# Start-up of the attention loop: separate staging buffers for the first head's four query chunks, split over the Vector and GpSimd engines

A Trainium2 kernel in raw Bass, reviewed for correctness before it was run.

## The reference

~~~python
import numpy as np
import jax
import jax.numpy as jnp
def _softmax(x, axis=-1):
    return jax.nn.softmax(x, axis=axis)
def _gelu(x):
    return jax.nn.gelu(x, approximate=True)
def _silu(x):
    return jax.nn.silu(x)
def _sigmoid(x):
    return jax.nn.sigmoid(x)
def _layernorm(x, axis=-1, eps=1e-05):
    m = jnp.mean(x, axis=axis, keepdims=True)
    v = jnp.var(x, axis=axis, keepdims=True)
    return (x - m) / jnp.sqrt(v + eps)
def _scatter_add(tgt, idx, src, axis=0):
    return tgt.at[idx].add(src)
def _segment_sum(src, seg, n):
    return jax.ops.segment_sum(src, seg, n)
kernel_name = 'mk_adaln_d1_jaxref_r8_110d16'
def setup_inputs(seed: int=0):
    np.random.seed(seed)
    _w = jnp.asarray
    def _L0_attn_setup():
        import jax, jax.numpy as jnp
        import numpy as np
        H = 256
        NH = 16
        NOPE = 128
        ROPE = 64
        VD = 128
        QR = 128
        KVR = 64
        ROPE_BASE = 10000.0
        EPS = 1e-06
        def rmsnorm(x, scale):
            var = jnp.mean(jnp.square(x), axis=-1, keepdims=True)
            return x * jax.lax.rsqrt(var + EPS) * scale
        def rope_cos_sin(seq_len, dim, offset=0):
            half = dim // 2
            inv_freq = 1.0 / ROPE_BASE ** (jnp.arange(half, dtype=jnp.float32) * 2.0 / dim)
            pos = jnp.arange(offset, offset + seq_len, dtype=jnp.float32)
            ang = pos[:, None] * inv_freq[None, :]
            return (jnp.cos(ang), jnp.sin(ang))
        def apply_rope_single(x, cos, sin):
            x1 = x[..., ::2]
            x2 = x[..., 1::2]
            c = cos[None, None, :, :]
            s = sin[None, None, :, :]
            rotated = jnp.stack([x1 * c - x2 * s, x1 * s + x2 * c], axis=-1)
            return rotated.reshape(x.shape)
        key = jax.random.key(seed)
        ks = jax.random.split(key, 12)
        B, S = (2, 256)
        w = lambda k, shp: jax.random.normal(k, shp, dtype=jnp.float32) * 0.02
        return {'x': jax.random.normal(ks[0], (B, S, H), dtype=jnp.float32), 'W_cq': w(ks[1], (H, QR)), 'q_scale': jnp.ones((QR,), dtype=jnp.float32), 'W_dq_nope': w(ks[2], (QR, NH * NOPE)), 'W_dq_rope': w(ks[3], (QR, NH * ROPE)), 'W_ckv': w(ks[4], (H, KVR)), 'kv_scale': jnp.ones((KVR,), dtype=jnp.float32), 'W_dk_nope': w(ks[5], (KVR, NH * NOPE)), 'W_dv': w(ks[6], (KVR, NH * VD)), 'W_krope': w(ks[7], (H, ROPE)), 'W_o': w(ks[8], (NH * VD, H))}
    _L0_attn_in = _L0_attn_setup()
    def _L0_ffn_setup():
        import jax, jax.numpy as jnp
        import numpy as np
        DIM = 256
        HID = 704
        ZERO_POINT = 128.0
        def _qlinear(x, wq, scale):
            W = (wq.astype(jnp.float32) - ZERO_POINT) * scale[:, None]
            return jnp.einsum('bsd,hd->bsh', x, W)
        key = jax.random.key(seed)
        ks = jax.random.split(key, 7)
        B, S = (4, 256)
        sg = jax.random.uniform(ks[1], (HID,)) * (0.02 / np.sqrt(DIM)) + 0.0001
        su = jax.random.uniform(ks[3], (HID,)) * (0.02 / np.sqrt(DIM)) + 0.0001
        sd = jax.random.uniform(ks[5], (DIM,)) * (0.02 / np.sqrt(HID)) + 0.0001
        return {'x': jax.random.normal(ks[0], (B, S, DIM), dtype=jnp.float32), 'wq_gate': jax.random.randint(ks[2], (HID, DIM), 0, 32, dtype=jnp.int32), 's_gate': sg, 'wq_up': jax.random.randint(ks[4], (HID, DIM), 0, 32, dtype=jnp.int32), 's_up': su, 'wq_down': jax.random.randint(ks[6], (DIM, HID), 0, 32, dtype=jnp.int32), 's_down': sd}
    _L0_ffn_in = _L0_ffn_setup()
    _L0_c = _w((lambda *s: np.random.randn(*s).astype(np.float32) * 0.05)(1, 256))
    _L0_wmod = _w((lambda *s: np.random.randn(*s).astype(np.float32) * 0.05)(256, 6 * 256) * 256 ** (-0.5))
    _d = {'L0_attn_x': _L0_attn_in['x'], 'L0_attn_W_cq': _L0_attn_in['W_cq'], 'L0_attn_q_scale': _L0_attn_in['q_scale'], 'L0_attn_W_dq_nope': _L0_attn_in['W_dq_nope'], 'L0_attn_W_dq_rope': _L0_attn_in['W_dq_rope'], 'L0_attn_W_ckv': _L0_attn_in['W_ckv'], 'L0_attn_kv_scale': _L0_attn_in['kv_scale'], 'L0_attn_W_dk_nope': _L0_attn_in['W_dk_nope'], 'L0_attn_W_dv': _L0_attn_in['W_dv'], 'L0_attn_W_krope': _L0_attn_in['W_krope'], 'L0_attn_W_o': _L0_attn_in['W_o'], 'L0_ffn_wq_gate': _L0_ffn_in['wq_gate'], 'L0_ffn_s_gate': _L0_ffn_in['s_gate'], 'L0_ffn_wq_up': _L0_ffn_in['wq_up'], 'L0_ffn_s_up': _L0_ffn_in['s_up'], 'L0_ffn_wq_down': _L0_ffn_in['wq_down'], 'L0_ffn_s_down': _L0_ffn_in['s_down'], 'L0_c': _L0_c, 'L0_wmod': _L0_wmod}
    _x0 = _d['L0_attn_x']
    _d['L0_attn_x'] = jax.random.normal(jax.random.fold_in(jax.random.key(seed), 1), (1, 2048, 256), dtype=_x0.dtype)
    del _x0
    return _d
def reference(L0_attn_x, L0_attn_W_cq, L0_attn_q_scale, L0_attn_W_dq_nope, L0_attn_W_dq_rope, L0_attn_W_ckv, L0_attn_kv_scale, L0_attn_W_dk_nope, L0_attn_W_dv, L0_attn_W_krope, L0_attn_W_o, L0_ffn_wq_gate, L0_ffn_s_gate, L0_ffn_wq_up, L0_ffn_s_up, L0_ffn_wq_down, L0_ffn_s_down, L0_c, L0_wmod):
    def _L0_attn_ref(x, W_cq, q_scale, W_dq_nope, W_dq_rope, W_ckv, kv_scale, W_dk_nope, W_dv, W_krope, W_o):
        import jax, jax.numpy as jnp
        import numpy as np
        H = 256
        NH = 16
        NOPE = 128
        ROPE = 64
        VD = 128
        QR = 128
        KVR = 64
        ROPE_BASE = 10000.0
        EPS = 1e-06
        def rmsnorm(x, scale):
            var = jnp.mean(jnp.square(x), axis=-1, keepdims=True)
            return x * jax.lax.rsqrt(var + EPS) * scale
        def rope_cos_sin(seq_len, dim, offset=0):
            half = dim // 2
            inv_freq = 1.0 / ROPE_BASE ** (jnp.arange(half, dtype=jnp.float32) * 2.0 / dim)
            pos = jnp.arange(offset, offset + seq_len, dtype=jnp.float32)
            ang = pos[:, None] * inv_freq[None, :]
            return (jnp.cos(ang), jnp.sin(ang))
        def apply_rope_single(x, cos, sin):
            x1 = x[..., ::2]
            x2 = x[..., 1::2]
            c = cos[None, None, :, :]
            s = sin[None, None, :, :]
            rotated = jnp.stack([x1 * c - x2 * s, x1 * s + x2 * c], axis=-1)
            return rotated.reshape(x.shape)
        B, S, _ = x.shape
        norm_q = rmsnorm(x @ W_cq, q_scale)
        q_nope = (norm_q @ W_dq_nope).reshape(B, S, NH, NOPE)
        q_rope = (norm_q @ W_dq_rope).reshape(B, S, NH, ROPE)
        norm_kv = rmsnorm(x @ W_ckv, kv_scale)
        k_nope = (norm_kv @ W_dk_nope).reshape(B, S, NH, NOPE)
        value = (norm_kv @ W_dv).reshape(B, S, NH, VD)
        k_rope = (x @ W_krope).reshape(B, S, 1, ROPE)
        q_nope = q_nope.transpose(0, 2, 1, 3)
        q_rope = q_rope.transpose(0, 2, 1, 3)
        k_nope = k_nope.transpose(0, 2, 1, 3)
        k_rope = k_rope.transpose(0, 2, 1, 3)
        value = value.transpose(0, 2, 1, 3)
        cos, sin = rope_cos_sin(S, ROPE, offset=0)
        q_rope = apply_rope_single(q_rope, cos, sin)
        k_rope = apply_rope_single(k_rope, cos, sin) / NH
        full_head_dim = NOPE + ROPE
        query = jnp.concatenate([q_nope, q_rope], axis=-1)
        key = jnp.concatenate([k_nope, jnp.broadcast_to(k_rope, k_nope.shape[:-1] + (ROPE,))], axis=-1)
        scale = 1.0 / jnp.sqrt(jnp.asarray(full_head_dim, dtype=x.dtype))
        scores = jnp.einsum('bhqd,bhkd->bhqk', query, key) * scale
        causal = jnp.tril(jnp.ones((S, S), dtype=jnp.bool_))
        scores = jnp.where(causal[None, None, :, :], scores, -1000000000.0)
        attn = jax.nn.softmax(scores, axis=-1)
        out = jnp.einsum('bhqk,bhkd->bhqd', attn, value)
        out = out.transpose(0, 2, 1, 3).reshape(B, S, NH * VD)
        return out @ W_o
    def _L0_ffn_ref(x, wq_gate, s_gate, wq_up, s_up, wq_down, s_down):
        import jax, jax.numpy as jnp
        import numpy as np
        DIM = 256
        HID = 704
        ZERO_POINT = 128.0
        def _qlinear(x, wq, scale):
            W = (wq.astype(jnp.float32) - ZERO_POINT) * scale[:, None]
            return jnp.einsum('bsd,hd->bsh', x, W)
        gate = _qlinear(x, wq_gate, s_gate)
        gate = jax.nn.silu(gate)
        up = _qlinear(x, wq_up, s_up)
        return _qlinear(gate * up, wq_down, s_down)
    x = L0_attn_x
    mod = (_silu(L0_c) @ L0_wmod).reshape(L0_c.shape[0], 6, 1, -1)
    sa, ca, ga, sb, cb, gb = (mod[:, 0], mod[:, 1], mod[:, 2], mod[:, 3], mod[:, 4], mod[:, 5])
    ga = (2 * (ga >= 0) - 1) * jnp.maximum(jnp.abs(ga), 0.25)
    gb = (2 * (gb >= 0) - 1) * jnp.maximum(jnp.abs(gb), 0.25)
    h = _layernorm(x, axis=-1) * (1 + ca) + sa
    x = x + ga * _L0_attn_ref(h, L0_attn_W_cq, L0_attn_q_scale, L0_attn_W_dq_nope, L0_attn_W_dq_rope, L0_attn_W_ckv, L0_attn_kv_scale, L0_attn_W_dk_nope, L0_attn_W_dv, L0_attn_W_krope, L0_attn_W_o)
    h = _layernorm(x, axis=-1) * (1 + cb) + sb
    x = x + gb * _L0_ffn_ref(h, L0_ffn_wq_gate, L0_ffn_s_gate, L0_ffn_wq_up, L0_ffn_s_up, L0_ffn_wq_down, L0_ffn_s_down)
    return x
_drawn_inputs = setup_inputs
def setup_inputs(seed=0):
    import zlib
    import numpy as np
    out = dict(_drawn_inputs(seed))
    spreads = {'L0_attn_q_scale': (1.0, 0.6), 'L0_attn_kv_scale': (1.0, 0.6)}
    factors = {'L0_attn_W_cq': 8.0,
     'L0_attn_W_dq_nope': 8.0,
     'L0_attn_W_dq_rope': 8.0,
     'L0_attn_W_ckv': 8.0,
     'L0_attn_W_dk_nope': 8.0,
     'L0_attn_W_dv': 8.0,
     'L0_attn_W_krope': 8.0,
     'L0_attn_W_o': 8.0,
     'L0_ffn_s_gate': 8.0,
     'L0_ffn_s_up': 8.0,
     'L0_ffn_s_down': 8.0,
     'L0_c': 8.0,
     'L0_wmod': 8.0}
    for name, (base, spread) in spreads.items():
        noise = np.random.default_rng([zlib.crc32(name.encode()), seed]).standard_normal(out[name].shape)
        drawn = base * np.exp(spread * noise) if base else spread * noise
        out[name] = jnp.asarray(drawn.astype(out[name].dtype))
    for name, factor in factors.items():
        out[name] = (out[name] * factor).astype(out[name].dtype)
    return out
~~~

## The kernel before

This version passed the check below.

Parts that the change does not touch are left out, as marked.

~~~python
from contextlib import ExitStack
import numpy as np
import concourse.bass as bass
from concourse import mybir
F32 = mybir.dt.float32
F32R = mybir.dt.float32r
BF16 = mybir.dt.bfloat16
F16 = mybir.dt.float16
I32 = mybir.dt.int32
ALU = mybir.AluOpType
ACT = mybir.ActivationFunctionType
AX_X = mybir.AxisListType.X
P = 128
S = 2048
D = 256
DF = D // P
NH = 16
NOPE, ROPE, VD = 128, 64, 128
QR, KVR = 128, 64
HALF = ROPE // 2
HID, HIDP = 704, 768
HT = HIDP // P
ZERO_POINT = 128.0
NT = S // P
CH = 512
NC = S // CH
TPC = CH // P
RMS_EPS, LN_EPS = 1e-6, 1e-5
SCORE_SCALE = float((NOPE + ROPE) ** -0.5)
MASKED = -1e30
PSCALE = 1024.0
UNITS = [(i * P + P + CH - 1) // CH for i in range(NT)]
FIRST = [sum(UNITS[:i]) for i in range(NT)]
NU = sum(UNITS)
TILE_OF = [i for i in range(NT) for _ in range(UNITS[i])]
SBANKS = 5
WBANKS = 3
LEAD_S = 6
LEAD_E = 3
assert NU % SBANKS == 0
START = 6
QP_AFTER = {11: 0, 25: 1, 33: 2, 41: 3}
DVE_CHUNKS = 2
PV_BEFORE = {7: 0, 20: 1, 31: 2, 42: 3}
SUMS_EARLY, SUMS_LATE = NU - LEAD_S, NU
# ... lines 46 to 54 left out
MULTI = multi_before(NU - 1)
# ... lines 56 to 64 left out
USES = bank_order()
BANK = {use: n % WBANKS for n, use in enumerate(USES)}
BEFORE = {use: USES[n - WBANKS] for n, use in enumerate(USES) if n >= WBANKS}
assert (NU + 2 * NC) % WBANKS == 0
assert all(USES[-k] == ("t", START + NU - k) for k in range(1, WBANKS + 1))
def adaln_block(nc, x, w_cq, q_scale, w_qn, w_qr, w_ckv, kv_scale, w_kn, w_v, w_kr, w_o,
                wq_gate, s_gate, wq_up, s_up, wq_down, s_down, cond, w_mod,
                ident_in, mask_in, cos_q, sin_q, cos_k, sin_k, out):
    rl_dram = nc.dram_tensor("rl_scratch", [S], F32).ap()
    ot_dram = nc.dram_tensor("ot_scratch", [NH * KVR, S], F32).ap()
    with ExitStack() as whole:
        def alloc(ctx, name, shape, dt):
            return ctx.enter_context(nc.sbuf_tensor(name, shape, dt))
        def sem(name, ctx=whole):
            return ctx.enter_context(nc.semaphore(name))
# ... lines 80 to 85 left out
        SA, CA, GA, SB, CB, GB = (mod[:, 2 * k:2 * k + 2] for k in range(6))
# ... lines 87 to 106 left out
def prepare(nc, g, alloc):
# ... lines 108 to 111 left out
    SA, CA = g["SA"], g["CA"]
    k_hi, k_lo, nq_hi, nq_lo, vals = (g[k] for k in ("k_hi", "k_lo", "nq_hi", "nq_lo", "vals"))
    wq_hi, wq_lo, lsum = g["wq_hi"], g["wq_lo"], g["lsum"]
    with ExitStack() as ctx:
        def sb(name, shape, dt=F32):
            return alloc(ctx, name, shape, dt)
        def sem(name):
            return ctx.enter_context(nc.semaphore(name))
# ... lines 120 to 152 left out
        banks = [ctx.enter_context(nc.psum_tensor(f"prep{b}", [P, CH], F32)) for b in range(8)]
# ... lines 154 to 166 left out
        freed = [sem(f"freed{b}") for b in range(8)]
        dve_chain, act_chain = sem("dve_chain"), sem("act_chain")
        s_small, s_wqk, s_wx, s_wm, s_tab = sem("s_small"), sem("s_wqk"), sem("s_wx"), sem("s_wm"), sem("s_tab")
        s_x = [sem(f"s_x{c}") for c in range(NC)]
# ... lines 171 to 183 left out
        def bank(job):
            return banks[index[job] % 8]
        def job_done(eng, job):
            eng.wait_ge(pe_done, index[job] + 1)
        def taken(eng, job):
            eng.wait_ge(freed[index[job] % 8], index[job] // 8 + 1)
        class Order:
            def __init__(self, eng, chain):
                self.eng, self.chain, self.count, self.last = eng, chain, {}, None
            def did(self, ins, signal=None):
                s = signal if signal is not None else self.chain
                self.count[id(s)] = self.count.get(id(s), 0) + 1
                ins.then_inc(s, 1)
                self.last = (s, self.count[id(s)])
            def own(self):
                self.eng.wait_ge(*self.last)
        def free(ins, job):
            ins.then_inc(freed[index[job] % 8], 1)
# ... lines 202 to 216 left out
        @block.gpsimd
        def _(pool):
            pool.dma_start(wkn[:, :, :], w_kn.rearrange("r (h n) -> r h n", h=NH)).then_inc(s_wqk, 16)
            pool.dma_start(wqn[:, :, :], w_qn.rearrange("r (h n) -> r h n", h=NH)).then_inc(s_wqk, 16)
            pool.dma_start(wqr[:, :, :, :], w_qr.rearrange("r (h i e) -> r h i e", h=NH, e=2)).then_inc(s_wqk, 16)
            pool.dma_start(wx[:, :, 0:QR], w_cq.rearrange("(k p) n -> p k n", p=P)).then_inc(s_wx, 16)
            pool.dma_start(wx[:, :, QR:QR + KVR], w_ckv.rearrange("(k p) n -> p k n", p=P)).then_inc(s_wx, 16)
            pool.dma_start(wkr[:, :, :], w_kr.rearrange("(k p) n -> p k n", p=P)).then_inc(s_wx, 16)
            pool.dma_start(ck[:, :, :], cos_k.rearrange("(t p) i -> p t i", p=P)).then_inc(s_tab, 16)
            pool.dma_start(sk[:, :, :], sin_k.rearrange("(t p) i -> p t i", p=P)).then_inc(s_tab, 16)
        @block.vector
        def _(dve):
            o = Order(dve, dve_chain)
            did, own = o.did, o.own
            dve.memset(eps[:, 0:1], LN_EPS).then_inc(g["pv_done"], 2)
# ... lines 232 to 237 left out
            did(dve.tensor_copy(maskb[:, :], mk32[:, :]), consts_ready)
            did(dve.tensor_scalar(qs[:, :], qs[:, :], SCORE_SCALE, None, ALU.mult))
            dve.wait_ge(s_wqk, 48)
            did(dve.tensor_scalar(wkn[:, :, :], wkn[:, :, :], kvs[:, 0:1], None, ALU.mult), wkn_ready)
            for c in range(NC):
                dve.wait_ge(s_x[c], 16)
# ... lines 244 to 258 left out
            for t in range(NT):
                did(dve.tensor_scalar(xn[:, t, :], xs[:, t, :], mv[:, t, 0:1], rstd[:, t:t + 1],
                                      ALU.subtract, ALU.mult), xn_ready if t % TPC == TPC - 1 else None)
            job_done(dve, ("mod", 0))
            free(dve.tensor_copy(mod[:, :], bank(("mod", 0))[:, 0:12]), ("mod", 0))
            taken(dve, ("mod", 0))
            gates = mod[:, :].rearrange("p (s k f) -> p s k f", s=2, k=3)[:, :, 2, :]
            sign, size = gt[:, :, 0:2], gt[:, :, 2:4]
            did(dve.tensor_scalar(sign, gates, 0.0, 2.0, ALU.is_ge, ALU.mult))
            did(dve.tensor_scalar(size, gates, -1.0, None, ALU.mult))
            own()
            did(dve.tensor_scalar(sign, sign, -1.0, None, ALU.add))
            did(dve.tensor_tensor(size, gates, size, ALU.max))
            own()
            did(dve.tensor_scalar(size, size, 0.25, None, ALU.max))
            for base in (2, 8):
                did(dve.tensor_scalar(mod[:, base:base + 2], mod[:, base:base + 2], 1.0, None, ALU.add))
            own()
            did(dve.tensor_tensor(gates, sign, size, ALU.mult), mod_ready)
            for c in range(NC):
                if c >= 2:
                    job_done(dve, ("z", c - 2, 1))
                for f in range(DF):
                    taken(dve, ("xT", c, f))
                    did(dve.tensor_copy(h_hi[:, c % 2, f, :], h32[:, c % 2, f, :]))
                    own()
                    did(dve.tensor_tensor(h_lo[:, c % 2, f, :], h32[:, c % 2, f, :],
                                          h_hi[:, c % 2, f, :].bitcast(F32), ALU.subtract), h_split)
                if c == 0:
                    for k in range(2):
                        job_done(dve, ("A", k))
                        free(dve.tensor_scalar(wqa[:, 8 * k:8 * k + 8, 0:KVR],
                                               bank(("A", k))[:, :].rearrange("p (h j) -> p h j", h=8),
                                               qs[:, 0:1], None, ALU.mult), ("A", k))
                    for e in range(2):
                        did(dve.tensor_scalar(wqa[:, :, KVR + HALF * e:KVR + HALF * e + HALF], wqr[:, :, :, e],
                                              qs[:, 0:1], None, ALU.mult))
                    for k in range(2):
                        taken(dve, ("A", k))
                    own()
                    did(dve.tensor_copy(wq_hi[:, 0:NH, :], wqa[:, :, :]))
# ... lines 300 to 302 left out
            for c in range(NC):
                for k in range(2):
                    taken(dve, ("z", c, k))
            did(dve.tensor_tensor(sq[:, :, :], z[:, :, 0:QR], z[:, :, 0:QR], ALU.mult))
            own()
# ... lines 308 to 312 left out
            own()
            did(dve.tensor_scalar(ss[:, 0, :], ss[:, 0, :], 1.0 / QR, None, ALU.mult))
            did(dve.tensor_scalar(ss[:, 1, :], ss[:, 1, :], 1.0 / KVR, None, ALU.mult), ss_ready)
            dve.wait_ge(s_tab, 32)
            even, odd = z[:, :, QR + KVR:QR + KVR + HALF], z[:, :, QR + KVR + HALF:D]
# ... lines 318 to 325 left out
            for t in range(NT):
                did(dve.tensor_scalar(nqn[:, t, :], z[:, t, 0:QR], rz[:, 0, t:t + 1], None, ALU.mult))
                did(dve.tensor_scalar(kk[:, t, 0:KVR], z[:, t, QR:QR + KVR], rz[:, 1, t:t + 1], None, ALU.mult),
                    nk_ready if t % TPC == TPC - 1 else None)
            own()
            did(dve.tensor_copy(vals[:, :, 0:KVR], kk[:, :, 0:KVR]))
# ... lines 332 to 340 left out
        def _(act):
            act.wait_ge(s_small, 16 * 6)
            act.activation(sc[:, :], cs[:, :], ACT.Silu).then_inc(silu_ready, 1)
            for k in range(4):
                job_done(act, ("wqT", k))
                free(act.activation(wqT[:, 4 * k:4 * k + 4, :].rearrange("p h n -> p (h n)"),
                                    bank(("wqT", k))[:, :], ACT.Copy), ("wqT", k))
            for k in range(2):
                job_done(act, ("wkT", k))
                free(act.activation(wkT[:, 8 * k:8 * k + 8, :].rearrange("p h n -> p (h n)"),
                                    bank(("wkT", k))[:, :], ACT.Copy), ("wkT", k))
            act.wait_ge(var_ready, NT)
            act.activation(sd[:, :], mv[:, :, 1], ACT.Sqrt, bias=eps[:, 0:1]).then_inc(sd_ready, 1)
            act.wait_ge(mod_ready, 1)
            def take_z(c):
                for k in range(2):
                    job_done(act, ("z", c, k))
                    t = c * TPC + 2 * k
                    free(act.activation(z[:, t:t + 2, :].rearrange("p t n -> p (t n)"), bank(("z", c, k))[:, :],
                                        ACT.Copy), ("z", c, k))
            for c in range(NC):
                for f in range(DF):
# ... lines 363 to 373 left out
            for c in range(NC):
                for kind, hi in (("nT", nq_hi), ("kT", k_hi)):
                    job_done(act, (kind, c))
                    act.activation(hi[:, c * CH:(c + 1) * CH], bank((kind, c))[:, :], ACT.Copy).then_inc(hi_ready, 1)
        @block.tensor
        def _(pe):
            pe.wait_ge(s_small, 16 * 6)
            for n, job in enumerate(jobs):
# ... lines 382 to 399 left out
                elif kind == "A":
                    if job[1] == 0:
                        for k in range(2):
                            taken(pe, ("wkT", k))
                        for k in range(4):
                            taken(pe, ("wqT", k))
                    for k in range(8):
                        h = 8 * job[1] + k
# ... lines 408 to 430 left out
def attend(nc, g, alloc):
# ... lines 432 to 436 left out
    with ExitStack() as ctx:
        def sb(name, shape, dt=F32):
            return alloc(ctx, name, shape, dt)
        def sem(name):
            return ctx.enter_context(nc.semaphore(name))
        wh_hi = sb("wh_hi", [P, P], F32R)
        wh_lo = sb("wh_lo", [P, P], F32R)
        q_hi = sb("q_hi", [P, S], F32R)
        q_lo = sb("q_lo", [P, S], F32R)
        y = sb("y", [P, CH])
        yc = sb("yc", [P, CH])
        ys = sb("ys", [P, CH])
        zeros = sb("zeros", [P, CH])
        rb, on = cosr[0:KVR, :], sinr[0:KVR, :]
        oraw = sb("oraw", [KVR, S])
        tmp = sb("tmp", [KVR, CH])
        prob = sb("prob", [P, SBANKS, CH])
        pt = [[sb(f"pt{b}{part}", [P, n, CH], F16) for part in ("hi", "lo")] for b, n in ((0, 12), (1, 16))]
        mx = sb("mx", [P, NT, 4])
        nm = sb("nm", [P, NT])
        l = sb("l", [P, NT])
        rl = sb("rl", [P, 32])
        rlT = sb("rlT", [P, 32])
        sbank = [ctx.enter_context(nc.psum_tensor(f"scores{b}", [P, CH], F32)) for b in range(SBANKS)]
        wbank = [ctx.enter_context(nc.psum_tensor(f"work{b}", [P, CH], F32)) for b in range(WBANKS)]
        wh_ready = sem("wh_ready")
        qp_done = sem("qp_done")
        q_taken = sem("q_taken")
        q_ready = sem("q_ready")
        pool_chain, dve_chain = sem("pool_chain"), sem("dve_chain2")
        scored = sem("scored")
        unit_max = sem("unit_max")
        max_ready = sem("max_ready")
        exp_done = sem("exp_done")
        turned = sem("turned")
        hi_ready = sem("pthi_ready")
        lo_ready = sem("ptlo_ready")
        tmp_ready = sem("tmp_ready")
        l_chain = sem("l_chain")
        rl_ready = sem("rl_ready")
        rl_stored = sem("rl_stored")
        rb_loaded = sem("rb_loaded")
        ot_stored = sem("ot_stored")
        def after(h, per_head, k):
            return h * per_head + k
        def transposed(v, part):
            i, n = TILE_OF[v % NU], width(v) // P
            j0, r = (v % NU - FIRST[i]) * TPC, i % TPC
            return pt[(i // TPC) % 2][part][:, j0:j0 + n, r * P:(r + 1) * P]
        def turned_bank(v):
            return wbank[BANK[("t", v)]][:, 0:width(v)].rearrange("p (j q) -> p j q", q=P)
        def parts(eng, chain, c, taken, base):
            cols = slice(c * CH, (c + 1) * CH)
            rot, e, o = slice(KVR, P), slice(KVR, KVR + HALF), slice(KVR + HALF, P)
            eng.wait_ge(q_taken, taken)
            eng.tensor_tensor(yc[rot, :], y[rot, :], cosr[rot, cols], ALU.mult).then_inc(chain, 1)
            eng.wait_ge(chain, base + 1)
            eng.tensor_tensor(ys[e, :], y[o, :], sinr[o, cols], ALU.mult).then_inc(chain, 1)
            eng.wait_ge(chain, base + 2)
            eng.tensor_tensor(ys[o, :], y[e, :], sinr[e, cols], ALU.mult).then_inc(chain, 1)
            eng.wait_ge(chain, base + 3)
            eng.tensor_tensor(y[rot, :], yc[rot, :], ys[rot, :], ALU.add).then_inc(chain, 1)
            eng.wait_ge(chain, base + 4)
            eng.tensor_tensor(q_hi[:, cols], y[:, :], zeros[:, :], ALU.add).then_inc(chain, 1)
            eng.wait_ge(chain, base + 5)
            eng.tensor_tensor(q_lo[:, cols], y[:, :], q_hi[:, cols].bitcast(F32), ALU.subtract).then_inc(q_ready, 1)
        def outputs(c):
            return wbank[BANK[("o", c)]]
        ident_in = g["ident_in"]
        block = ctx.enter_context(nc.Block())
        @block.tensor
        def _(pe):
            def bank_free(h, use):
                kind, n = BEFORE[use]
                if kind == "t":
                    pe.wait_ge(lo_ready, after(h, NU, n + 1))
                elif kind == "q":
                    pe.wait_ge(q_taken, after(h, NC, NC + n + 1))
                else:
                    pe.wait_ge(o_taken, after(h, NC, 1 + n + 1))
            def project(b, c):
                cols = slice(c * CH, (c + 1) * CH)
                pe.matmul(b[:, :], wh_hi[:, :], nq_hi[:, cols], start=True, stop=False)
                pe.matmul(b[:, :], wh_hi[:, :], nq_lo[:, cols], start=False, stop=False)
                pe.matmul(b[:, :], wh_lo[:, :], nq_hi[:, cols], start=False, stop=True).then_inc(qp_done, 1)
            def score(h, v):
                u, n = v % NU, width(v)
                i = TILE_OF[u]
                if starts_chunk(v):
                    pe.wait_ge(q_ready, after(h, NC, chunk_of(v) + 1))
                if v >= SBANKS:
                    pe.wait_ge(exp_done, after(h, NU, v - SBANKS + 1))
                b, k0 = sbank[u % SBANKS], (u - FIRST[i]) * CH
                q, k = slice(i * P, (i + 1) * P), slice(k0, k0 + n)
                pe.matmul(b[:, 0:n], q_hi[:, q], k_hi[:, k], start=True, stop=False)
                pe.matmul(b[:, 0:n], q_hi[:, q], k_lo[:, k], start=False, stop=False)
                if u == FIRST[i] + UNITS[i] - 1:
                    pe.matmul(b[:, n - P:n], identb[:, :], maskb[:, :], start=False, stop=False)
                pe.matmul(b[:, 0:n], q_lo[:, q], k_hi[:, k], start=False, stop=True).then_inc(scored, 1)
            def values(h, c):
                last = FIRST[TPC * c + 3] + UNITS[TPC * c + 3] - 1
                pe.wait_ge(lo_ready, after(h, NU, last + 1))
                bank_free(h, ("o", c))
                for j in range(TPC * (c + 1)):
                    q0 = max(0, j - TPC * c) * P
                    for part in range(2):
                        ins = pe.matmul(outputs(c)[:, q0:CH], vals[:, j, :], pt[c % 2][part][:, j, q0:CH],
                                        start=(j == 0 and part == 0), stop=(j == TPC * c + TPC - 1 and part == 1))
                ins.then_inc(pv_done, 1)
            def step(h, v):
                if v >= START and v in PV_BEFORE:
                    values(h, PV_BEFORE[v])
                bank_free(h, ("t", v))
                for k in range(width(v) // P):
                    ins = pe.transpose(wbank[BANK[("t", v)]][:, k * P:(k + 1) * P],
                                       prob[:, v % SBANKS, k * P:(k + 1) * P], ident[:, :])
                ins.then_inc(turned, 1)
                score(h, v + LEAD_S)
                if v >= START and v in QP_AFTER:
                    c = QP_AFTER[v]
                    if c == 0:
                        pe.wait_ge(wh_ready, after(h, 1, 2))
                    bank_free(h, ("q", c))
                    project(wbank[BANK[("q", c)]], c)
            pe.wait_ge(wh_ready, 1)
            for c in range(NC):
                if c >= WBANKS:
                    pe.wait_ge(q_taken, c - WBANKS + 1)
                project(wbank[c % WBANKS], c)
            for v in range(LEAD_S):
                score(0, v)
# ... lines 568 to 570 left out
                for v in range(START, START + NU):
                    step(h, v)
        @block.vector
        def _(dve):
            def maximum(h, v):
                i, n = TILE_OF[v % NU], width(v)
                k, b = v % NU - FIRST[i], sbank[v % SBANKS][:, 0:n]
                dve.wait_ge(scored, after(h, NU, v + 1))
                if UNITS[i] == 1:
                    dve.tensor_reduce(nm[:, i:i + 1], b, AX_X, ALU.max, negate=True).then_inc(max_ready, 1)
                    return
                dve.tensor_reduce(mx[:, i, k:k + 1], b, AX_X, ALU.max).then_inc(unit_max, 1)
                if k == UNITS[i] - 1:
                    dve.wait_ge(unit_max, after(h, MULTI, multi_before(v)))
                    dve.tensor_reduce(nm[:, i:i + 1], mx[:, i, 0:UNITS[i]], AX_X, ALU.max,
                                      negate=True).then_inc(max_ready, 1)
            def low_parts(h, v):
                dve.wait_ge(hi_ready, after(h, NU, v + 1))
                dve.scalar_tensor_tensor(out=transposed(v, 1), in0=turned_bank(v), scalar=PSCALE,
                                         in1=transposed(v, 0), op0=ALU.mult, op1=ALU.subtract).then_inc(lo_ready, 1)
            def take_outputs(h, c):
                dve.wait_ge(on_ready, after(h, NC, c + 1))
                dve.wait_ge(tmp_ready, after(h, NC, c + 1))
                dve.scalar_tensor_tensor(out=oraw[:, c * CH:(c + 1) * CH], in0=outputs(c)[0:KVR, :], scalar=1.0 / PSCALE,
                                         in1=tmp[:, :], op0=ALU.mult, op1=ALU.add).then_inc(o_taken, 1)
            def step(h, v):
                if v == SUMS_EARLY:
                    dve.wait_ge(exp_done, after(h, NU, FIRST[12]))
                    dve.tensor_reduce(l[:, 0:12], lsum[:, 0:12, :], AX_X, ALU.add).then_inc(l_chain, 1)
                maximum(h, v + LEAD_S)
                low_parts(h, v)
                if v == SUMS_LATE:
                    dve.wait_ge(exp_done, after(h, NU, NU))
                    dve.tensor_reduce(l[:, 12:NT], lsum[:, 12:NT, :], AX_X, ALU.add).then_inc(l_chain, 1)
                    dve.wait_ge(l_chain, after(h, 3, 3))
                    dve.reciprocal(rl[:, 0:NT], l[:, :]).then_inc(l_chain, 1)
                    dve.wait_ge(l_chain, after(h, 3, 4))
                    dve.wait_ge(ot_stored, after(h, 16, 16))
                    dve.transpose(rlT[:, :], rl[:, :]).then_inc(rl_ready, 1)
                if v >= START and v in PV_BEFORE:
                    take_outputs(h, PV_BEFORE[v])
            dve.memset(rl[:, :], 0.0).then_inc(l_chain, 1)
            dve.wait_ge(s_rot, 32)
            dve.wait_ge(pool_chain, 2)
            for c in range(DVE_CHUNKS):
                parts(dve, dve_chain, c, c + 1, 5 * c)
            for v in range(LEAD_S):
                maximum(0, v)
            for v in range(START):
                step(0, v)
            with dve.Fori(0, NH) as h:
                for v in range(START, START + NU):
                    step(h, v)
        @block.scalar
        def _(act):
            def take_query(b, before):
                act.wait_ge(qp_done, before + 1)
                if not (isinstance(before, int) and before == 0):
                    act.wait_ge(q_ready, before)
                act.activation(y[:, :], b[:, :], ACT.Copy).then_inc(q_taken, 1)
            def exponentials(h, v):
                i, n = TILE_OF[v % NU], width(v)
                k = v % NU - FIRST[i]
                if k == 0:
                    act.wait_ge(max_ready, after(h, NT, i + 1 + NT * (v // NU)))
                act.activation(prob[:, v % SBANKS, 0:n], sbank[v % SBANKS][:, 0:n], ACT.Exp, bias=nm[:, i:i + 1],
                               accum_out=lsum[:, i, k:k + 1]).then_inc(exp_done, 1)
            def low_rows(h, c):
                act.wait_ge(pv_done, after(h, NC, 2 + c + 1))
                act.wait_ge(o_taken, after(h, NC, 1 + c))
                act.activation(tmp[:, :], outputs(c)[KVR:P, :], ACT.Copy, scale=1.0 / PSCALE).then_inc(tmp_ready, 1)
            def step(h, v):
                act.wait_ge(turned, after(h, NU, v + 1))
                if starts_chunk(v):
                    act.wait_ge(pv_done, after(h, NC, chunk_of(v) + 1))
                act.activation(transposed(v, 0), turned_bank(v), ACT.Copy, scale=PSCALE).then_inc(hi_ready, 1)
                if v >= START and v in QP_AFTER:
                    c = QP_AFTER[v]
                    take_query(wbank[BANK[("q", c)]], after(h, NC, NC + c))
                if v >= START and v in PV_BEFORE:
                    low_rows(h, PV_BEFORE[v])
                exponentials(h, v + LEAD_E)
            for c in range(NC):
                take_query(wbank[c % WBANKS], c)
            for v in range(LEAD_E):
                exponentials(0, v)
            for v in range(START):
                step(0, v)
            with act.Fori(0, NH) as h:
                for v in range(START, START + NU):
                    step(h, v)
        @block.gpsimd
        def _(pool):
            def load_weights(h):
                pool.tensor_copy(wh_hi[:, :], wq_hi[:, h, :]).then_inc(pool_chain, 1)
                pool.tensor_copy(wh_lo[:, :], wq_lo[:, h, :]).then_inc(wh_ready, 1)
            chain = 5 * NC + 1
            load_weights(0)
            pool.memset(zeros[:, :], 0.0).then_inc(pool_chain, 1)
            pool.wait_ge(s_rot, 32)
            for c in range(DVE_CHUNKS, NC):
                parts(pool, pool_chain, c, c + 1, 2 + 5 * (c - DVE_CHUNKS))
            load_weights(1)
            with pool.Fori(0, NH) as h:
                for c in range(NC):
                    parts(pool, pool_chain, c, after(h, NC, NC + c + 1),
                          after(h, chain, 3 + 5 * (NC - DVE_CHUNKS) + 5 * c))
                load_weights(h + 2)
                pool.wait_ge(rb_loaded, after(h, 16, 16))
                for c in range(NC):
                    cols = slice(c * CH, (c + 1) * CH)
                    pool.wait_ge(o_taken, after(h, NC, 1 + c + 1))
                    pool.tensor_tensor(on[:, cols], oraw[:, cols], rb[:, cols], ALU.mult).then_inc(on_ready, 1)
        @block.sync
        def _(sp):
            sp.dma_start(rlT[:, :], ident_in[:, 0:32]).then_inc(ot_stored, 16)
            with sp.Fori(0, NH) as h:
                row = sp.snap(h * KVR)
                sp.wait_ge(rl_ready, after(h, 1, 1))
                for a in range(4):
                    sp.dma_start(rl_dram.rearrange("(t p) -> t p", p=P)[:, 32 * a:32 * a + 32],
                                 rlT[32 * a:32 * a + NT, :]).then_inc(rl_stored, 16)
                sp.wait_ge(rl_stored, after(h, 64, 64))
                sp.wait_ge(ot_stored, after(h, 16, 16))
                sp.dma_start(rb, rl_dram.rearrange("(a s) -> a s", a=1).to_broadcast([KVR, S])).then_inc(rb_loaded, 16)
                sp.wait_ge(on_ready, after(h, NC, 2 * NC))
                sp.dma_start(ot_dram[bass.ds(row, KVR), :], on).then_inc(ot_stored, 16)
            sp.wait_ge(ot_stored, 16 * (NH + 1))
def finish(nc, g, alloc):
    with ExitStack() as ctx:
        def sb(name, shape, dt=F32):
            return alloc(ctx, name, shape, dt)
        g["b_hi"] = sb("b_hi", [P, NH // 2, D], F32R)
        g["b_lo"] = sb("b_lo", [P, NH // 2, D], F32R)
        g["gu_hi"] = sb("gu_hi", [P, 2, DF, HIDP], F32R)
        g["gu_lo"] = sb("gu_lo", [P, 2, DF, HIDP], F32R)
        g["dn_hi"] = sb("dn_hi", [P, HT, D], F32R)
        g["dn_lo"] = sb("dn_lo", [P, HT, D], F32R)
        last_weights(nc, g, alloc)
        last_layers(nc, g, alloc)
def last_weights(nc, g, alloc):
    w_v, w_o, ident, kvs = g["w_v"], g["w_o"], g["ident"], g["kvs"]
    b_hi, b_lo, gu_hi, gu_lo, dn_hi, dn_lo = (g[k] for k in ("b_hi", "b_lo", "gu_hi", "gu_lo", "dn_hi", "dn_lo"))
    full = HID // P
    rest = HID - full * P
    with ExitStack() as ctx:
        def sb(name, shape, dt=F32):
            return alloc(ctx, name, shape, dt)
        def sem(name):
            return ctx.enter_context(nc.semaphore(name))
# ... lines 721 to 729 left out
        banks = [ctx.enter_context(nc.psum_tensor(f"lw{b}", [P, CH], F32)) for b in range(8)]
# ... lines 731 to 744 left out
        hi_done = sem("lw_hi")
        taken = sem("lw_taken")
        vt_taken = sem("vt_taken")
        wv_ready = sem("wv_ready")
# ... lines 749 to 758 left out
        @block.gpsimd
        def _(pool):
            pool.dma_start(wdi[:, :, :], g["wq_down"].rearrange("(f p) n -> p f n", p=P)).then_inc(s_d, 16)
            for f in range(DF):
                pool.dma_start(sdn[:, f:f + 1], g["s_down"][f * P:(f + 1) * P].rearrange("(p a) -> p a", a=1)).then_inc(s_d, 16)
            for a, s in enumerate((g["s_gate"], g["s_up"])):
                for m in range(full):
                    pool.dma_start(sg[:, a, m:m + 1], s[m * P:(m + 1) * P].rearrange("(p a) -> p a", a=1)).then_inc(s_sg, 16)
                pool.dma_start(sg[0:rest, a, full:full + 1], s[full * P:HID].rearrange("(p a) -> p a", a=1)).then_inc(s_sg, 16)
        @block.vector
        def _(dve):
            dve.memset(wg[:, :, full, :], 0.0).then_inc(zeroed, 1)
            dve.memset(wd[:, :, HID:HIDP], 0.0).then_inc(zeroed, 1)
            dve.wait_ge(s_v, 16)
            dve.tensor_scalar(wv[:, :, :], wv[:, :, :], kvs[:, 0:1], None, ALU.mult).then_inc(wv_ready, 1)
            dve.wait_ge(s_i, 64)
            dve.wait_ge(s_sg, 16 * 2 * HT)
# ... lines 776 to 785 left out
            for n, job in enumerate(jobs):
# ... lines 787 to 789 left out
                dve.wait_ge(hi_done, n - 1)
                dve.tensor_tensor(lo, banks[n % 8][:, 0:hi.shape[-1]], hi.bitcast(F32), ALU.subtract).then_inc(taken, 1)
        @block.scalar
        def _(act):
            for n, job in enumerate(jobs):
                act.wait_ge(pe_done, n + 1)
                if job[0] == "vT":
                    act.activation(wvT[:, 8 * n:8 * n + 8, :].rearrange("p h n -> p (h n)"), banks[n][:, :],
                                   ACT.Copy).then_inc(vt_taken, 1)
                else:
                    hi = dest[job][0]
                    act.activation(hi, banks[n % 8][:, 0:hi.shape[-1]], ACT.Copy).then_inc(hi_done, 1)
        @block.tensor
        def _(pe):
            for n, job in enumerate(jobs):
# ... lines 805 to 807 left out
                elif n >= 10:
                    pe.wait_ge(taken, n - 9)
                if job[0] == "vT":
                    pe.wait_ge(wv_ready, 1)
# ... lines 812 to 833 left out
def last_layers(nc, g, alloc):
    x, out, ot_dram, ident, eps = g["x"], g["out"], g["ot_dram"], g["ident"], g["eps"]
    GA, SB, CB, GB = g["GA"], g["SB"], g["CB"], g["GB"]
    b_hi, b_lo, gu_hi, gu_lo, dn_hi, dn_lo = (g[k] for k in ("b_hi", "b_lo", "gu_hi", "gu_lo", "dn_hi", "dn_lo"))
    NP = NH // 2
    events = [("X", 0), ("T", 0)]
    for c in range(NC):
        for m in range(HT):
            events.append(("GU", c, m))
            if m == 1 and c:
                events.append(("O", c - 1))
            if m == 2 and c + 1 < NC:
                events.append(("X", c + 1))
            if m == 3 and c + 1 < NC:
                events.append(("T", c + 1))
            if m:
# ... lines 850 to 852 left out
    with ExitStack() as ctx:
        def sb(name, shape, dt=F32):
            return alloc(ctx, name, shape, dt)
        def sem(name):
            return ctx.enter_context(nc.semaphore(name))
# ... lines 858 to 864 left out
        banks = [ctx.enter_context(nc.psum_tensor(f"ll{b}", [P, CH], F32)) for b in range(8)]
# ... lines 866 to 870 left out
        with nc.Block() as block:
# ... lines 872 to 879 left out
            def _(act):
                act.dma_start(xs[:, :, :], x.rearrange("a (t p) d -> p (a t) d", p=P)).then_inc(s_x, 16)
                for c in range(NC):
# ... lines 883 to 885 left out
                    for f in range(DF):
                        act.activation(yT[:, c % 2, f, :], banks[2 * (c % 2) + f][:, :], ACT.Copy,
                                       scale=GA[:, f:f + 1]).then_inc(y_ready, 1)
                act.wait_ge(mv_ready, NT)
# ... lines 890 to 921 left out
            def _(pe):
# ... lines 923 to 931 left out
                for c in range(NC):
                    if c >= 2:
                        pe.wait_ge(y_ready, 2 * (c - 1))
                    for a in range(NP):
                        pe.wait_ge(o_split, NP * c + a + 1)
                        for q, (w, o) in enumerate(((b_hi, o_hi), (b_hi, o_lo), (b_lo, o_hi))):
                            for f in range(DF):
                                last = pe.matmul(banks[2 * (c % 2) + f][:, :], w[:, a, f * P:(f + 1) * P], o[:, a, :],
                                                 start=(a == 0 and q == 0), stop=(a == NP - 1 and q == 2))
                        last.then_inc(pair_used, 1)
                    if c:
# ... lines 943 to 957 left out
        with nc.Block() as block:
# ... lines 959 to 1010 left out
            def _(act):
                for e in events:
# ... lines 1013 to 1020 left out
                    elif kind == "GU":
# ... lines 1022 to 1025 left out
                        act.activation(sl[:, n % 2, :], banks[2 * (n % 2)][:, :], ACT.Silu).then_inc(silu_done, 1)
                    elif kind == "DN" and e[2] == HT - 1:
                        act.wait_ge(dn_done, HT * (c + 1))
                        if c:
                            act.wait_ge(o_turned, 2 * c)
                        for f in range(DF):
                            act.activation(fT[:, f, :], banks[6 + f][:, :], ACT.Copy, scale=GB[:, f:f + 1]).then_inc(f_taken, 1)
            @block.tensor
            def _(pe):
                for at, e in enumerate(events):
# ... lines 1036 to 1071 left out
                    elif kind == "DN":
                        n = HT * c + e[2]
                        pe.wait_ge(a_split, n + 1)
                        if e[2] == 0 and c:
                            pe.wait_ge(f_taken, 2 * c)
                        for f in range(DF):
                            cols = slice(f * P, (f + 1) * P)
                            for q, (w, a) in enumerate(((dn_hi, a_hi), (dn_hi, a_lo), (dn_lo, a_hi))):
                                last = pe.matmul(banks[6 + f][:, :], w[:, e[2], cols], a[:, n % 2, :],
                                                 start=(e[2] == 0 and q == 0), stop=(e[2] == HT - 1 and q == 2))
                        last.then_inc(dn_done, 1)
_INS = ["L0_attn_x", "L0_attn_W_cq", "L0_attn_q_scale", "L0_attn_W_dq_nope", "L0_attn_W_dq_rope", "L0_attn_W_ckv",
# ... lines 1084 to 1086 left out
def shape_constants():
    f = np.float32
    inv = (f(1.0) / np.power(f(10000.0), np.arange(HALF, dtype=f) * f(2.0) / f(ROPE))).astype(f)
    ang = np.arange(S, dtype=f)[:, None] * inv[None, :]
    cos, sin = np.cos(ang).astype(f), np.sin(ang).astype(f)
    return {
# ... lines 1093 to 1099 left out
def kernel(**inputs):
# ... lines 1101 to 1105 left out
    for name, a in given.items():
        arrays[f"in_{name}_dram"] = a
        args.append(nc.dram_tensor(f"in_{name}_dram", a.shape, mybir.dt.from_np(a.dtype), kind="ExternalInput").ap())
    out = nc.dram_tensor("out_dram", (1, S, D), F32, kind="ExternalOutput").ap()
# ... lines 1110 to 1113 left out
~~~

## The change

Before the head loop starts, the four projected query chunks of head 0 used to go through one staging tile `y`, so each PSUM evacuation waited for the previous chunk to be rotated and split. The new version gives every first-head chunk its own staging area. Three of them, and GpSimd's two rotation temporaries, are parked as float32 views in slots of `pt[0]` that the attention loop does not fill until query chunk 2. ScalarE can then empty all four projections back to back while VectorE rotates chunks 0 and 1 and GpSimd rotates chunks 2 and 3 at the same time. A wait on `q_ready` keeps the chunks' completion counts in order.

~~~diff
--- before.py
+++ after.py
@@ -484,9 +484,12 @@
             j0, r = (v % NU - FIRST[i]) * TPC, i % TPC
             return pt[(i // TPC) % 2][part][:, j0:j0 + n, r * P:(r + 1) * P]
         def turned_bank(v):
             return wbank[BANK[("t", v)]][:, 0:width(v)].rearrange("p (j q) -> p j q", q=P)
-        def parts(eng, chain, c, taken, base):
+        parked = [pt[0][part][:, TPC:12, :].rearrange("p (k e) n -> p k (e n)", e=2).bitcast(F32)
+                  for part in range(2)]
+        first_y = [y] + [parked[0][:, k, :] for k in range(3)]
+        def parts(eng, chain, c, taken, base, y=y, yc=yc, ys=ys, before=None):
             cols = slice(c * CH, (c + 1) * CH)
             rot, e, o = slice(KVR, P), slice(KVR, KVR + HALF), slice(KVR + HALF, P)
             eng.wait_ge(q_taken, taken)
             eng.tensor_tensor(yc[rot, :], y[rot, :], cosr[rot, cols], ALU.mult).then_inc(chain, 1)
@@ -498,8 +501,10 @@
             eng.tensor_tensor(y[rot, :], yc[rot, :], ys[rot, :], ALU.add).then_inc(chain, 1)
             eng.wait_ge(chain, base + 4)
             eng.tensor_tensor(q_hi[:, cols], y[:, :], zeros[:, :], ALU.add).then_inc(chain, 1)
             eng.wait_ge(chain, base + 5)
+            if before is not None:
+                eng.wait_ge(q_ready, before)
             eng.tensor_tensor(q_lo[:, cols], y[:, :], q_hi[:, cols].bitcast(F32), ALU.subtract).then_inc(q_ready, 1)
         def outputs(c):
             return wbank[BANK[("o", c)]]
         ident_in = g["ident_in"]
@@ -612,9 +617,9 @@
             dve.memset(rl[:, :], 0.0).then_inc(l_chain, 1)
             dve.wait_ge(s_rot, 32)
             dve.wait_ge(pool_chain, 2)
             for c in range(DVE_CHUNKS):
-                parts(dve, dve_chain, c, c + 1, 5 * c)
+                parts(dve, dve_chain, c, c + 1, 5 * c, first_y[c])
             for v in range(LEAD_S):
                 maximum(0, v)
             for v in range(START):
                 step(0, v)
@@ -622,13 +627,8 @@
                 for v in range(START, START + NU):
                     step(h, v)
         @block.scalar
         def _(act):
-            def take_query(b, before):
-                act.wait_ge(qp_done, before + 1)
-                if not (isinstance(before, int) and before == 0):
-                    act.wait_ge(q_ready, before)
-                act.activation(y[:, :], b[:, :], ACT.Copy).then_inc(q_taken, 1)
             def exponentials(h, v):
                 i, n = TILE_OF[v % NU], width(v)
                 k = v % NU - FIRST[i]
                 if k == 0:
@@ -645,14 +645,17 @@
                     act.wait_ge(pv_done, after(h, NC, chunk_of(v) + 1))
                 act.activation(transposed(v, 0), turned_bank(v), ACT.Copy, scale=PSCALE).then_inc(hi_ready, 1)
                 if v >= START and v in QP_AFTER:
                     c = QP_AFTER[v]
-                    take_query(wbank[BANK[("q", c)]], after(h, NC, NC + c))
+                    act.wait_ge(qp_done, after(h, NC, NC + c + 1))
+                    act.wait_ge(q_ready, after(h, NC, NC + c))
+                    act.activation(y[:, :], wbank[BANK[("q", c)]][:, :], ACT.Copy).then_inc(q_taken, 1)
                 if v >= START and v in PV_BEFORE:
                     low_rows(h, PV_BEFORE[v])
                 exponentials(h, v + LEAD_E)
             for c in range(NC):
-                take_query(wbank[c % WBANKS], c)
+                act.wait_ge(qp_done, c + 1)
+                act.activation(first_y[c][:, :], wbank[c % WBANKS][:, :], ACT.Copy).then_inc(q_taken, 1)
             for v in range(LEAD_E):
                 exponentials(0, v)
             for v in range(START):
                 step(0, v)
@@ -668,9 +671,10 @@
             load_weights(0)
             pool.memset(zeros[:, :], 0.0).then_inc(pool_chain, 1)
             pool.wait_ge(s_rot, 32)
             for c in range(DVE_CHUNKS, NC):
-                parts(pool, pool_chain, c, c + 1, 2 + 5 * (c - DVE_CHUNKS))
+                parts(pool, pool_chain, c, c + 1, 2 + 5 * (c - DVE_CHUNKS), first_y[c],
+                      parked[1][:, 0, :], parked[1][:, 1, :], c)
             load_weights(1)
             with pool.Fori(0, NH) as h:
                 for c in range(NC):
                     parts(pool, pool_chain, c, after(h, NC, NC + c + 1),
~~~

## The check

The check is the build for the chip, then a run in the instruction-level simulator with its race detector on. The run must end, and the outputs must be finite and agree with the reference within bounds. The ways it can end:

A. it passes
B. a data race: two accesses to the same memory (SBUF, PSUM or DRAM) that nothing orders, a PSUM bank conflict among them
C. a semaphore race: a wait that different increments can meet, or an increment or clear that is not ordered with a wait and can change what the wait sees
D. deadlock or hang: instructions wait on each other for ever, whether the build finds the cycle, the simulator stops, or the run times out
E. NaN or inf turns up in an output or on the way
F. wrong values: finite, but they differ from the reference by more than the check allows
G. a read of memory that was never written or still holds another tile's data, or an access out of bounds
H. the build refuses the kernel: no space, an operand or instruction that the hardware rules do not allow, or a check of the builder such as low-precision accumulation
I. the chip stops the program with an error

## The review, before the run

**Parked memory against its later owner.** This is the riskiest place.
- `pt[0][part][:, TPC:12, :]` is [128, 8, 512] F16. After the rearrange and bitcast it is [128, 4, 512] F32, so `parked[.][:, k, :]` covers j slots 4+2k and 5+2k.
- `first_y[1..3]` takes slots 4–9 of the hi tile. GpSimd's `yc` and `ys` take slots 4–7 of the lo tile.
- UNITS is 1,1,1,1,2,2,2,2,3,3,3,3,4,4,4,4, so FIRST[8]=12 and NU=40.
- Query chunk 0 writes only slots 0–3 of `pt[0]`. Units 4–11 go to `pt[1]`, and unit 12 writes slots 0–3.
- The first write to slots 4 and up is therefore v=13. ScalarE has already passed v=11, where `QP_AFTER` makes it run `act.wait_ge(q_ready, after(h, NC, NC + c))`, which is 4 for h=0, c=0.
- The fourth increment comes from GpSimd's `q_lo` for chunk 3, so every parked read has completed.
- VectorE's lo write at v=13 waits for `hi_ready` 14, which inherits that order.
- `values(h, 0)` at v=7 reads slots 0–3 only. The read of slots 4–11 at v=31 sees only bytes that `transposed` rewrote.

**`q_ready` with two producers.**
- VectorE makes increments 1 and 2 in program order.
- GpSimd passes `before=c`, so its chunk 2 `q_lo` waits for 2 and its chunk 3 `q_lo` waits for 3.
- The count is therefore 1, 2, 3, 4 for chunks 0 to 3. PE's `wait_ge(q_ready, chunk_of(v) + 1)` cannot be met by the wrong chunk.
- In the loop GpSimd is the only producer, and it starts after `q_taken` 5, which follows `q_ready` 4.

**`q_taken`, `qp_done` and the work banks.**
- ScalarE alone increments `q_taken`, in order. It waits for `qp_done` c+1 each time.
- PE projects chunk 3 into `wbank[0]` only after `q_taken` 1.
- Later bank reuse waits on `q_taken`, which still means that the PSUM read is done. Dropping the prologue's `q_ready` waits does not weaken it.

**Default `y`, `yc`, `ys`.**
- VectorE uses `y` for chunk 0 only, and `yc`/`ys` for chunks 0 and 1. Its own `chain` waits through base+5 separate the reuse.
- GpSimd's parked temporaries are reused for chunk 3 after its base+4 wait for chunk 2.
- ScalarE next writes `y` at v=11, behind `q_ready` 4. GpSimd next writes `yc` behind `q_taken` 5.
- The default arguments bind the outer tiles, and the loop call keeps them.

**Chain counts.** `pool_chain` is 2 after the first copy and the memset, 12 after two chunks, and 13 after `load_weights(1)`. This matches the loop base `3 + 5 * (NC - DVE_CHUNKS)`.

**Weights.** `load_weights(1)` follows GpSimd's wait for `q_taken` 4, so all four projections have finished with `wh_hi` and `wh_lo`.

**Deadlock.**
- ScalarE's four takes need only PE. PE's fourth projection needs only the first take.
- VectorE needs `pool_chain` 2, which GpSimd signals before its chunks.
- GpSimd then waits for VectorE's two chunks, and before the head loop VectorE waits for nothing later from GpSimd. There is no cycle.

**Initialisation and numerics.**
- Each staging area is fully written by the ScalarE copy. Only the rotary halves of `yc` and `ys` are read, and they are written first.
- The arithmetic is unchanged, and partition starts are as before.

**Least trusted place.** `.bitcast(F32)` on an F16 access pattern changes the element size. Bitcasts elsewhere in the shown code are F32R to F32, the same size. The merged last dimension is contiguous with an even count of 1024, and the slot offset of 4096 bytes is a multiple of 4. The reinterpretation is therefore well formed if the builder scales the last dimension. The builder's rule is not visible here, which leaves some risk of a refusal.

Chances: A 88%, B 4%, C 2%, D 1%, E 0.5%, F 1%, G 0.5%, H 2.5%, I 0.5%.
Forecast: A

## The result

The version failed with a data race.

~~~text
RaceCondition: Serialization hazard (Pool instruction with Q7 core 4 writing SBUF partitions 64-79 then Pool instruction with Q7 core 0 writing SBUF partitions 64-79): the earlier instruction is Pool instruction #15 and engine Pool is only synchronized with Pool instructions through #14 when the current instruction issues; two Q7 cores both reading, or both writing, the same 16 SBUF partitions at the same time can corrupt data and hang the Pool engine (seen on trn2 hardware). Make the Pool engine wait for the earlier instruction's completion before it issues the current one.
Earlier instruction:
I-2128 :  PL Memset out=[dt.float32@zeros_set:[[512, 128], [1, 512]]] mode=Const constant=0  update:S[pool_chain]++1
Current instruction:
I-2131 :  PL TensorTensor wait:S[q_taken]>=3 out=[dt.float32@pt0lo_set+197632:[[3072, 64], [1, 512]]] in=[dt.float32@pt0hi_set+198144:[[3072, 64], [1, 512]], dt.float32@cosr_set+132096:[[2048, 64], [1, 512]]] op=AluOpType.mult  update:S[pool_chain]++1
~~~

## The repair

A later version passed the same check. Against the failing version:

~~~diff
--- before.py
+++ after.py
@@ -666,18 +666,22 @@
         def _(pool):
             def load_weights(h):
                 pool.tensor_copy(wh_hi[:, :], wq_hi[:, h, :]).then_inc(pool_chain, 1)
                 pool.tensor_copy(wh_lo[:, :], wq_lo[:, h, :]).then_inc(wh_ready, 1)
             chain = 5 * NC + 1
             load_weights(0)
             pool.memset(zeros[:, :], 0.0).then_inc(pool_chain, 1)
             pool.wait_ge(s_rot, 32)
             for c in range(DVE_CHUNKS, NC):
+                if c == DVE_CHUNKS:
+                    pool.wait_ge(pool_chain, 2)
+                else:
+                    pool.wait_ge(q_ready, c)
                 parts(pool, pool_chain, c, c + 1, 2 + 5 * (c - DVE_CHUNKS), first_y[c],
                       parked[1][:, 0, :], parked[1][:, 1, :], c)
             load_weights(1)
             with pool.Fori(0, NH) as h:
                 for c in range(NC):
                     parts(pool, pool_chain, c, after(h, NC, NC + c + 1),
                           after(h, chain, 3 + 5 * (NC - DVE_CHUNKS) + 5 * c))
                 load_weights(h + 2)
                 pool.wait_ge(rb_loaded, after(h, 16, 16))
~~~

## Why

**The pair.** The tool names a Pool `Memset` of `zeros` and a Pool `TensorTensor` that waits for `q_taken` 3.
- The wait is `eng.wait_ge(q_taken, taken)` with `taken = c + 1`, so c = 2, GpSimd's first prologue chunk.
- The offsets agree. 197632 = 64·3072 + 1024, which is row 64 and slot 4 of the lo tile, `parked[1][:, 0, :]`. 198144 = 64·3072 + 1536 is `first_y[2]`.
- The instruction is therefore the first line of `parts`, `eng.tensor_tensor(yc[rot, :], y[rot, :], cosr[rot, cols], ALU.mult)`.

**Why the two collide.** They share no byte. The memset covers 128 partitions, so core 4 writes partitions 64–79. The product covers only `rot = slice(KVR, P)`, 64 partitions starting at 64, and the message gives partitions 64–79 of it to core 0. Two cores thus write the same 16 partitions, and the second instruction may issue only once the first is known to be complete.

**What ordered them before.** Pool had no wait of its own for the memset before this product. The order came round through other engines:
- VectorE ran `dve.wait_ge(pool_chain, 2)`, which includes the memset, and then produced `q_ready` 1 and 2.
- ScalarE's `take_query` for c = 2 ran `act.wait_ge(q_ready, before)` with 2, and only then raised `q_taken` to 3.

So `q_taken` 3 used to imply that the memset was done.

**What the change removed.** The prologue on ScalarE now waits only for `act.wait_ge(qp_done, c + 1)`. `qp_done` leads back through PE to `pe.wait_ge(wh_ready, 1)`, the completion of the `wh_lo` copy. That copy is the Pool instruction just before the memset, which fits "synchronized with Pool instructions through #14" with the memset as #15. Only this first product is exposed to the memset. The next instruction in `parts` follows `eng.wait_ge(chain, base + 1)`, which is 3 and needs the memset's increment.

**A second place.** The same removal exposes the step from chunk 2 to chunk 3.
- Chunk 2 ends with `q_lo` on 128 partitions, counted on `q_ready`. Chunk 3 begins with the 64-partition product behind `q_taken` 4.
- Formerly ScalarE's take of chunk 3 waited for `q_ready` 3. Now nothing waits for it before that product.
- The new `eng.wait_ge(q_ready, before)` stands only in front of `q_lo`, five instructions too late.

The run stopped at the first report, so this second hazard was not reported.

**The repair.**
- `pool.wait_ge(pool_chain, 2)` makes Pool wait for the memset before chunk 2. Only the `wh_hi` copy and the memset have raised that count by then, so 2 means both are complete.
- `pool.wait_ge(q_ready, c)` with c = 3 waits for chunk 2's `q_lo`. The first two counts are VectorE's and the third is GpSimd's, because chunk 2's `q_lo` itself waits for 2.
- Both are waits on completion, so they restore the missing order and do not merely quiet the check. Chunk 2 still need not wait for VectorE's chunks before it starts.

The parked views, the bitcast, `first_y` and the extra arguments of `parts` stay as they were and did not cause the fault. After the repair, the `before` wait is redundant for chunk 3 but still orders chunk 2's increment.

The loop needed no repair. ScalarE kept `act.wait_ge(q_ready, after(h, NC, NC + c))` there, and PE's `wh_ready` wait covers the weight copies before chunk 0.

**Not settled.** A version with only the first new wait was not run, so the report it would give for chunk 3 is inferred from the code.

## On a chip

The tool message says that two Q7 cores writing the same 16 partitions can corrupt data and hang the Pool engine, and that this was seen on trn2 hardware; the Trainium skill (GPSIMD Engine Reference) confirms that a core starts its share of the next instruction as soon as its own share of the previous one is done, while others may still be writing theirs. Whether these instructions overlap in time on a chip was not run: the memset has the three projections and copies behind `q_taken` 3 in which to finish, while chunk 3's first product can follow chunk 2's `q_lo` at once.

## The review in hindsight

The review stopped short at "Dropping the prologue's `q_ready` waits does not weaken it." That holds for reuse of the PSUM work banks, the only use for which it was argued. The removed wait also made `q_taken` 3 imply VectorE's first two chunks, and through `dve.wait_ge(pool_chain, 2)` the end of Pool's memset.

The review counted that "`pool_chain` is 2 after the first copy and the memset" and noted that VectorE waits for it. It did not ask whether Pool itself waits for it. Its ordering checks dealt with shared bytes and semaphore counts; none looked at two Pool instructions that share no byte.

The code showed the missing wait; that core 0 takes partitions 64–79 of the product is known here from the tool message alone. `pool.memset(zeros[:, :], 0.0)` covers all 128 partitions. The next Pool compute instruction starts at `rot = slice(KVR, P)`, that is at partition 64, and the only waits between them are for `s_rot` and `q_taken`. Tracing `q_taken` 3 back through `qp_done` ends at `wh_ready` 1, one Pool instruction short of the memset.

The checks of parked slots, `q_ready` order, deadlock and the bitcast are consistent with the repaired version, which keeps all of them and passed.

## What to carry to other kernels

When a change removes a wait, list everything that it implied, for the waiting engine and for each engine that waits on that one in turn, including the completion of such an engine's own earlier instructions. On GpSimd, program order does not order the eight cores. Place that wait or drain before the first such instruction of the new work; one further down does not cover it.
